# A change to a kernel

A Trainium2 kernel in Tile for eight cores. Each change is traced through the code before it is run; then its result is given, and at the end why.

## The inputs

From the reference program:

~~~python
kernel_name = 'mk_adaln_d1_jaxref_r4_297c4b'
~~~

The reference program's inputs, by name, type and shape, before any split over the cores:

~~~text
L0_attn_hidden_states: bfloat16 [2, 2048, 256]
L0_attn_ln_gamma: bfloat16 [256]
L0_attn_ln_beta: bfloat16 [256]
L0_attn_W_qkv: bfloat16 [768, 256]
L0_attn_b_qkv: bfloat16 [768]
L0_attn_W_out: bfloat16 [256, 256]
L0_attn_b_out: bfloat16 [256]
L0_ffn_gate_w: bfloat16 [8, 256]
L0_ffn_gate_b: bfloat16 [8]
L0_ffn_w1: bfloat16 [8, 256, 256]
L0_ffn_b1: bfloat16 [8, 256]
L0_ffn_w2: bfloat16 [8, 256, 256]
L0_ffn_b2: bfloat16 [8, 256]
L0_ffn_w3: bfloat16 [8, 256, 256]
L0_ffn_b3: bfloat16 [8, 256]
L0_c: bfloat16 [2, 256]
L0_wmod: bfloat16 [256, 1536]
~~~

## The kernel

This version passes the check below.

~~~python
import numpy as np
import concourse.bass as bass
import concourse.tile as tile
from concourse import mybir
from concourse.libnrt import (
    PhysicalAddress,
    get_dma_mask_from_physical,
    logical_to_physical_core_id,
)
from concourse.masks import make_identity
F32 = mybir.dt.float32
BF = mybir.dt.bfloat16
U32 = mybir.dt.uint32
ALU = mybir.AluOpType
ACTF = mybir.ActivationFunctionType
ET = mybir.EngineType
EPS = 1e-5
VW = 17
SLOT = 512 + 2 * 16 * VW
BLOCKS = [(0, 0, 128), (1, 0, 128), (2, 0, 128), (3, 0, 128)]
HALF, POS = (0, 1, 0, 1), (0, 0, 1, 1)
KEYS = [(0, 0), (0, 2), (0, 1), (1, 0), (1, 2), (0, 3), (2, 0), (2, 2), (3, 0), (3, 2)]
KEYS += [(d, t) for d in (1, 2, 3) for t in (1, 3)]
RATE = 0.75
def input_shard_spec():
    return {
        "L0_attn_hidden_states": ("core_a", ("core_b", "hbm"), None),
        "L0_c": ("core_a", None),
    }
def _phys(arm, r):
    chip = arm.logical - arm.logical % 8
    return logical_to_physical_core_id(chip + r, arm.node_id_4, trn_type="TRN2")
def _engines(mask, n, taken=0):
    mine = [e for e in range(16) if (mask & ~taken) >> e & 1][:n]
    assert len(mine) == n
    return sum(1 << e for e in mine)
def kernel(tc, ins, outs):
    nc = tc.nc
    V, S, P, T = nc.vector, nc.scalar, nc.gpsimd, nc.tensor
    g = lambda n: ins["L0_" + n]
    x_d, c_d, wmod_d = g("attn_hidden_states"), g("c"), g("wmod")
    out_d = outs[0]
    nb = len(BLOCKS)
    with (
        tc.sbuf_pool(name="sb", bufs=1) as sb,
        tc.sbuf_pool(name="wk", bufs=2) as wk,
        tc.psum_pool(name="ps", bufs=1) as ps,
    ):
        rot = [6, 7]
        def bank(k, shape, dt=F32, name="bk"):
            return ps.tile(shape, dt, offset=2048 * k, name=name)
        def otile(shape, dt=F32):
            rot.append(rot.pop(0))
            return bank(rot[-1], shape, dt, "o")
        res = sb.tile([128, 4, 256], BF, name="res")
        gbuf = sb.tile([128, 4, 8, 256], BF, name="gbuf")
        rslow = sb.tile([128, 4, 256], BF, name="rslow")
        gslow = sb.tile([128, 4, 8, 256], BF, name="gslow")
        rall = sb.tile([128, 4, 17], F32, name="rall")
        flag = sb.tile([128, 2], BF, name="flag")
        gflag = sb.tile([128, 8, 2], BF, name="gflag")
        ok = sb.tile([1, 1], mybir.dt.int32, name="ok")
        cc = sb.tile([128, 2], BF, name="cc")
        nc.scalar.dma_start(out=cc[:], in_=c_d[0].rearrange("(c p) -> p c", p=128))
        xt = sb.tile([128, 4, 256], BF, name="xt")
        xv = x_d[0].rearrange("(t p) f -> p t f", p=128)
        nc.sync.dma_start(out=xt[:, 0:2], in_=xv[:, 0:2])
        wm = sb.tile([128, 2, 512], BF, name="wm")
        wm2 = sb.tile([128, 2, 1024], BF, name="wm2")
        wmv = wmod_d[:, :].rearrange("(c p) n -> p c n", p=128)
        nc.sync.dma_start(out=wm[:], in_=wmv[:, :, 0:512])
        wqkv = sb.tile([128, 6, 256], BF, name="wqkv")
        wqv = g("attn_W_qkv")[:, :].rearrange("(n p) f -> p n f", p=128)
        nc.sync.dma_start(out=wqkv[:, 0:4], in_=wqv[:, 0:4])
        pcol = sb.tile([128, 10], BF, name="pcol")
        nc.sync.dma_start(out=pcol[:, 0:2], in_=g("attn_ln_gamma")[:].rearrange("(c p) -> p c", p=128))
        nc.sync.dma_start(out=xt[:, 2:4], in_=xv[:, 2:4])
        nc.sync.dma_start(out=wqkv[:, 4:6], in_=wqv[:, 4:6])
        nc.sync.dma_start(out=pcol[:, 2:4], in_=g("attn_ln_beta")[:].rearrange("(c p) -> p c", p=128))
        nc.sync.dma_start(out=pcol[:, 4:10], in_=g("attn_b_qkv")[:].rearrange("(c p) -> p c", p=128))
        tab = np.zeros((128, 14), np.float32)
        par = (np.arange(128) // 16) % 2
        tab[:, 0] = 0.25 * (par == 0)
        tab[:, 1] = 0.25 * (par == 1)
        tab[:, 2:10] = np.arange(8)
        for r in range(4):
            tab[32 * r : 32 * r + 32, 10 + r] = 1.0
        tab_d = nc.inline_tensor(tab)
        ct = sb.tile([128, 14], F32, name="ct")
        nc.sync.dma_start(ct[:], tab_d[:])
        nc.sync.dma_start(out=wm2[:], in_=wmv[:, :, 512:1536])
        wo = sb.tile([128, 2, 256], BF, name="wo")
        nc.sync.dma_start(out=wo[:], in_=g("attn_W_out")[:, :].rearrange("(n p) f -> p n f", p=128))
        rows = sb.tile([24, 256], BF, name="rows")
        nc.sync.dma_start(out=rows[0:8, :], in_=g("ffn_gate_w")[:, :])
        nc.sync.dma_start(out=rows[8:16, :], in_=g("ffn_b1")[:, :])
        nc.sync.dma_start(out=rows[16:24, :], in_=g("ffn_b2")[:, :])
        bo = sb.tile([128, 256], BF, name="bo")
        nc.sync.dma_start(out=bo[:], in_=g("attn_b_out")[:].partition_broadcast(128))
        gateb = sb.tile([128, 8], BF, name="gateb")
        nc.sync.dma_start(out=gateb[:], in_=g("ffn_gate_b")[:].partition_broadcast(128))
        b3 = sb.tile([8, 256], BF, name="b3")
        nc.sync.dma_start(out=b3[:], in_=g("ffn_b3")[:, :])
        w1 = sb.tile([128, 8, 2, 256], BF, name="w1")
        w2 = sb.tile([128, 8, 2, 256], BF, name="w2")
        w3 = sb.tile([128, 8, 2, 256], BF, name="w3")
        order = tc.manual_schedule(engines={ET.PE, ET.Activation, ET.DVE, ET.Pool})
        order.__enter__()
        warm = sb.tile([128, 1], F32, name="warm")
        V.memset(warm[:], 0.0)
        S.activation(warm[:], warm[:], ACTF.Exp)
        negsel = sb.tile([128, 16], F32, name="negsel")
        nhalf = sb.tile([128, 4], F32, name="nhalf")
        V.memset(nhalf[:], -0.5)
        idb = sb.tile([128, 128], BF, name="idb")
        make_identity(nc, idb[:])
        kvs = [[sb.tile([128, SLOT], BF, name=f"kv{d}{x}") for x in "ab"] for d in range(4)]
        def vslot(t):
            return t[:, 512:SLOT].rearrange("p (t h e) -> p t h e", t=2, h=16)
        for x in range(2):
            P.memset(vslot(kvs[0][x])[:, :, :, 16:17], 1.0)
        idf = sb.tile([128, 128], F32, name="idf")
        make_identity(nc, idf[:])
        def rstd(dst, var, sl=slice(0, 128)):
            n = dst.shape[1]
            P.tensor_scalar(dst, var, EPS, None, op0=ALU.add)
            P.tensor_tensor(dst, dst, nhalf[sl, 0:n], op=ALU.pow)
        mv = sb.tile([128, 4, 2], F32, name="mv")
        rs = sb.tile([128, 4], F32, name="rs")
        def ln_stats(dst_mv, src):
            st = wk.tile([128, 6], F32, name="st", bufs=4)
            V.bn_stats(out=st[:], in_=src)
            V.bn_aggr(out=dst_mv, in_=st[:])
        def xhat(t, dst):
            nm = sb.tile([128, 1], F32, name=f"nm{t}")
            P.tensor_scalar(nm[:], mv[:, t, 0:1], rs[:, t : t + 1], -1.0, op0=ALU.mult, op1=ALU.mult)
            S.activation(dst, xt[:, t, :], ACTF.Identity, bias=nm[:], scale=rs[:, t : t + 1])
        ln_stats(mv[:, 0, :], xt[:, 0, :])
        rstd(rs[:, 0:1], mv[:, 0:1, 1])
        ex = sb.tile([128, 2], F32, name="ex")
        S.activation(ex[:], cc[:], ACTF.Exp, scale=-1.0)
        V.tensor_scalar(ex[:], ex[:], 1.0, None, op0=ALU.add)
        V.reciprocal(ex[:], ex[:])
        sbc = sb.tile([128, 2, 2, 128], BF, name="sbc")
        V.tensor_tensor(sbc[:, 0], ex[:].unsqueeze(2).to_broadcast([128, 2, 128]),
                        cc[:].unsqueeze(2).to_broadcast([128, 2, 128]), op=ALU.mult)
        shi = sbc[:, 0, :, 0]
        ln_stats(mv[:, 1, :], xt[:, 1, :])
        rstd(rs[:, 1:2], mv[:, 1:2, 1])
        sa = sb.tile([128, 256], F32, name="sa")
        c1 = sb.tile([128, 256], F32, name="c1")
        pms = [bank(6, [128, 256], name="pm"), bank(7, [128, 256], name="pm")]
        for half in (1, 0):
            for k in range(2):
                T.matmul(pms[half][:], lhsT=sbc[:, 0, k, :], rhs=wm[:, k, half * 256 : half * 256 + 256], start=k == 0, stop=k == 1)
        V.tensor_scalar(c1[:], pms[1][:], 1.0, None, op0=ALU.add)
        S.copy(sa[:], pms[0][:])
        n1 = sb.tile([128, 256], F32, name="n1")
        wT = sb.tile([128, 2, 768], BF, name="wT")
        wTr = sb.tile([128, 2, 512], BF, name="wTr")
        pw = [bank(c, [128, 768], BF, "pw") for c in range(2)]
        for ns in ((0, 1, 2, 3), (4, 5)):
            for c in range(2):
                for n in ns:
                    T.transpose(pw[c][:, n * 128 : n * 128 + 128], wqkv[:, n, c * 128 : c * 128 + 128], idb[:])
        colsa = sb.tile([128, 10], F32, name="colsa")
        def weights():
            V.tensor_copy(colsa[:, 0:2], pcol[:, 0:2])
            for c in range(2):
                S.activation(wT[:, c, :], pw[c][:], ACTF.Copy, scale=colsa[:, c : c + 1])
        def raw():
            V.tensor_copy(colsa[:, 2:10], pcol[:, 2:10])
            for c in range(2):
                S.copy(wTr[:, c, 0:256], pw[c][:, 0:256])
        h = sb.tile([128, 4, 256], F32, name="h")
        ys = sb.tile([128, 4, 256], BF, name="ys")
        xnT = sb.tile([128, 2, 4, 128], BF, name="xnT")
        qp = sb.tile([128, 2, 4, 2, 128], BF, name="qp")
        qz = [sb.tile([128, 4, 2, 2, 128], BF, name=f"qz{t}") for t in range(4)]
        bqc = sb.tile([128, 2], F32, name="bqc")
        mv2s, rs2s = {}, {}
        tmps = {}
        def stats_a(t):
            tmps[t] = tmp = wk.tile([128, 256], F32, name="tmp")
            V.scalar_tensor_tensor(tmp[:], xt[:, t, :], mv[:, t, 0:1], c1[:], op0=ALU.subtract, op1=ALU.mult)
        def stats(t):
            V.scalar_tensor_tensor(h[:, t, :], tmps[t][:], rs[:, t : t + 1], sa[:], op0=ALU.mult, op1=ALU.add)
        def stats2(t):
            mv2s[t] = mv2 = wk.tile([128, 2], F32, name="mv2", bufs=4)
            rs2s[t] = rs2 = wk.tile([128, 1], F32, name="rs2", bufs=4)
            ln_stats(mv2[:], h[:, t, :])
            V.tensor_scalar(rs2[:], mv2[:, 1:2], EPS, None, op0=ALU.add)
            P.tensor_tensor(rs2[:], rs2[:], nhalf[:, 0:1], op=ALU.pow)
        def norm2(t):
            V.tensor_scalar(ys[:, t, :], h[:, t, :], mv2s[t][:, 0:1], rs2s[t][:], op0=ALU.subtract, op1=ALU.mult)
        turned = {}
        def turn(t):
            turned[t] = pt = bank(2 if t == 0 else 7, [128, 256], BF, "pt")
            for c in range(2):
                T.transpose(pt[:, c * 128 : c * 128 + 128], ys[:, t, c * 128 : c * 128 + 128], idb[:])
        def x_evac(t):
            V.tensor_copy(xnT[:, :, t, :], turned[t][:].rearrange("p (c q) -> p c q", c=2))
        def q_mm(t, pq):
            for n in range(2):
                for c in range(2):
                    T.matmul(pq[:, n * 128 : n * 128 + 128], lhsT=wT[:, c, n * 128 : n * 128 + 128],
                             rhs=xnT[:, c, t, :], start=c == 0, stop=c == 1)
        def q_evac(t, pq):
            for n in range(2):
                V.scalar_tensor_tensor(
                    qp[:, n, t], pq[:, n * 128 : n * 128 + 128].unsqueeze(1).to_broadcast([128, 2, 128]),
                    bqc[:, n : n + 1], ct[:, 0:2].unsqueeze(2).to_broadcast([128, 2, 128]),
                    op0=ALU.add, op1=ALU.mult)
        pkvs = {}
        def proj(t):
            if t == 0:
                pkvs["q"] = pq = bank(4, [128, 256], name="pq")
                q_mm(0, pq[:])
            if t == 0:
                pk, pv = bank(3, [128, 256], name="pk")[:], bank(5, [128, 256], name="pv")[:]
            else:
                pkv = bank((0, 5, 6, 6)[t], [128, 512], name="pkv")
                pk, pv = pkv[:, 0:256], pkv[:, 256:512]
            pkvs[t] = pk, pv
            for n in range(2):
                for c in range(2):
                    T.matmul(pk[:, n * 128 : n * 128 + 128], lhsT=wT[:, c, 256 + n * 128 : 384 + n * 128],
                             rhs=xnT[:, c, t, :], start=c == 0, stop=c == 1)
            for c in range(2):
                T.matmul(pv, lhsT=xnT[:, c, t, :], rhs=wT[:, c, 512:768], start=c == 0, stop=c == 1)
        def k_evac(t):
            (S.copy if t == 0 else V.tensor_copy)(kvs[0][HALF[t]][:, 0:512].rearrange("p (n q) -> p n q", n=2)[:, :, POS[t] * 128 : POS[t] * 128 + 128],
                          pkvs[t][0].rearrange("p (n q) -> p n q", n=2))
        def v_evac(t):
            (S.copy if t < 1 else V.tensor_copy)(
                vslot(kvs[0][HALF[t]])[:, POS[t], :, 0:16], pkvs[t][1].rearrange("p (h d) -> p h d", h=16))
        cctx = tc.collective(replica_groups=[list(range(8))], shared_outs=[k[:] for ks in kvs[1:] for k in ks] + [gbuf[:], gslow[:], gflag[:]], sems=9 + nb)
        cx = cctx.__enter__()
        def send(x):
            for arm in tc.SwitchCoreId([ET.Pool]):
                me = arm.logical % 8
                taken = 0
                for d in range(1, 4):
                    ph = _phys(arm, me ^ d)
                    m = _engines(get_dma_mask_from_physical(arm.pa.phys, ph), 5, taken)
                    taken |= m
                    pa = PhysicalAddress.from_phys(ph)
                    cx.remote_dma_fused([bass.RemoteDMATransfer(
                        dma_engine_mask=m, srcs=[kvs[0][x][:]],
                        dsts=[bass.Dst(kvs[d][x][:], rid=pa.rid, pnc=pa.pnc, write_sem=cx.sems[3 * x + d - 1].sem)])])
            for d in range(3):
                cx.wait_inc(cx.sems[3 * x + d], 5, acquire=[kvs[d + 1][x][:]])
        def slot(kt):
            d, t = KEYS[kt]
            return kvs[d][HALF[t]][:]
        def kpos(kt):
            return POS[KEYS[kt][1]]
        def kslot(n, kt):
            o = n * 256 + kpos(kt) * 128
            return slot(kt)[:, o : o + 128]
        cols = sb.tile([128, 2, 24], F32, name="cols")
        ga = sb.tile([128, 256], F32, name="ga")
        gb = sb.tile([128, 256], F32, name="gb")
        gbb = sb.tile([128, 256], BF, name="gbb")
        modc = sb.tile([128, 4], F32, name="modc")
        woT = sb.tile([128, 2, 256], BF, name="woT")
        boe = sb.tile([128, 256], F32, name="boe")
        base = sb.tile([128, 4, 256], F32, name="base")
        wtmp = sb.tile([128, 4, 2, 2, 32], BF, name="wtmp")
        ind = sb.tile([8, 8, 128], BF, name="ind")
        ones = sb.tile([128, 128], BF, name="ones")
        def setup():
            for w, nm in ((w1, "ffn_w1"), (w2, "ffn_w2"), (w3, "ffn_w3")):
                P.tensor_copy(w[0:1, 0, 0, 0:1], kvs[1][1][0:1, 0:1])
                nc.sync.dma_start(out=w[:], in_=g(nm)[:, :, :].rearrange("e (c p) o -> p e c o", p=128))
            sf = sb.tile([128, 2], F32, name="sf")
            V.tensor_tensor(sf[:], ex[:], cc[:], op=ALU.mult)
            V.tensor_tensor(sbc[:, 1], sf[:].unsqueeze(2).to_broadcast([128, 2, 128]), sbc[:, 0], op=ALU.subtract)
            for t in range(4):
                if t:
                    pq = otile([128, 256])
                    q_mm(t, pq[:])
                    q_evac(t, pq[:])
                    yield 0.8, -9
                for r in range(4):
                    V.tensor_scalar(qz[t][:, r], qp[:, :, t], ct[:, 10 + r : 11 + r], None, op0=ALU.mult)
                spread.add(t)
                yield 0.8, -9
            pm2 = otile([128, 2, 256])
            for i, off in enumerate((0, 768)):
                for k in range(4):
                    T.matmul(pm2[:, i], lhsT=sbc[:, k // 2, k % 2, :], rhs=wm2[:, k % 2, off : off + 256], start=k == 0, stop=k == 3)
            src = wk.tile([128, 2, 256], F32, name="gsrc", bufs=1)
            V.tensor_copy(src[:], pm2[:])
            sg = wk.tile([128, 2, 256], F32, name="sg", bufs=1)
            V.tensor_scalar(sg[:], src[:], 0.0, 2.0, op0=ALU.is_ge, op1=ALU.mult)
            V.tensor_scalar(sg[:], sg[:], -1.0, None, op0=ALU.add)
            V.scalar_tensor_tensor(src[:], src[:], -1.0, src[:], op0=ALU.mult, op1=ALU.max)
            for i, dst in enumerate((ga, gb)):
                V.scalar_tensor_tensor(dst[:], src[:, i], 0.25, sg[:, i], op0=ALU.max, op1=ALU.mult)
            yield 1.2, 0.3
            pv = otile([128, 2, 256], BF)
            for c in range(2):
                for n in range(2):
                    T.transpose(pv[:, c, n * 128 : n * 128 + 128], wqkv[:, 4 + n, c * 128 : c * 128 + 128], idb[:])
            V.tensor_copy(wTr[:, :, 256:512], pv[:])
            yield 1.2, 0.3
            woN = sb.tile([128, 2, 256], BF, name="woN")
            pw = otile([128, 2, 256], BF)
            for c in range(2):
                for n in range(2):
                    T.transpose(pw[:, c, n * 128 : n * 128 + 128], wo[:, n, c * 128 : c * 128 + 128], idb[:])
            V.tensor_copy(woN[:], pw[:])
            for i in range(4):
                V.tensor_copy(wtmp[:, i], wo[:, i % 2, :].rearrange("o (t r e) -> o r t e", t=2, r=4)[:, 2 * (i // 2) : 2 * (i // 2) + 2])
            yield 1.2, 0.3
            pbv = otile([128, 2])
            for n in range(2):
                for c in range(2):
                    T.matmul(pbv[:, n : n + 1], lhsT=wTr[:, c, 256 + n * 128 : 384 + n * 128], rhs=pcol[:, 2 + c : 3 + c],
                             start=c == 0, stop=c == 1)
            bvc = sb.tile([128, 2], F32, name="bvc")
            V.tensor_tensor(bvc[:], pbv[:], colsa[:, 8:10], op=ALU.add)
            bvb = sb.tile([128, 2, 128], BF, name="bvb")
            V.tensor_copy(bvb[:], bvc[:].unsqueeze(2).to_broadcast([128, 2, 128]))
            yield 0.6, -9
            pb = otile([128, 256])
            for c in range(2):
                T.matmul(pb[:], lhsT=bvb[:, c, :], rhs=woN[:, c, :], start=c == 0, stop=c == 1)
            V.tensor_tensor(boe[:], pb[:], bo[:], op=ALU.add)
            for t in range(4):
                P.tensor_tensor(base[:, t, :], h[:, t, :], boe[:], op=ALU.add)
                P.tensor_tensor(base[:, t, :], base[:, t, :], ga[:], op=ALU.mult)
                P.tensor_tensor(base[:, t, :], base[:, t, :], xt[:, t, :], op=ALU.add)
            yield 0.6, -9
            pw = otile([128, 2, 256], BF)
            for c in range(2):
                for n in range(2):
                    T.transpose(pw[:, c, n * 128 : n * 128 + 128], wtmp[:, 2 * c + n].rearrange("p a b c -> p (a b c)"), idb[:])
            V.tensor_tensor(woT[:], pw[:], ga[:].unsqueeze(1).to_broadcast([128, 2, 256]), op=ALU.mult)
            yield 0.6, -9
            pt = otile([128, 2, 24], BF)
            for c in range(2):
                T.transpose(pt[:, c, :], rows[:, c * 128 : c * 128 + 128], idb[0:24, 0:24])
            V.tensor_copy(cols[:], pt[:])
            yield 0.6, -9
            pc = otile([128, 4])
            for j in range(4):
                off = 256 + 128 * j
                for k in range(2):
                    T.matmul(pc[:, j : j + 1], lhsT=wm2[:, k, off : off + 128], rhs=shi[:, k : k + 1], start=k == 0, stop=k == 1)
            V.tensor_copy(modc[:, 0:2], pc[:, 0:2])
            V.tensor_scalar(modc[:, 2:4], pc[:, 2:4], 1.0, None, op0=ALU.add)
            V.tensor_copy(gbb[:], gb[:])
            V.tensor_copy(ind[:], idb[0:8, 0:8].unsqueeze(2).to_broadcast([8, 8, 128]))
            V.memset(ones[:], 1.0)
            V.tensor_tensor(b3[:], b3[:], gbb[0:8], op=ALU.mult)
            yield 0.6, -9
            for e in range(8):
                V.tensor_tensor(w3[:, e], w3[:, e], gbb[:].unsqueeze(1).to_broadcast([128, 2, 256]), op=ALU.mult)
                yield 0.6, -9
        sent = []
        def flush_out(b):
            blk, p0, nq = BLOCKS[b]
            od = out_d[:, :, :].rearrange("a (r b p) f -> b p (a r) f", r=4, p=128)
            nc.sync.dma_start(out=od[blk][p0 : p0 + nq], in_=gbuf[p0 : p0 + nq, blk])
        tail = []
        def finish(b):
            if slow:
                return
            blk, p0, nq = BLOCKS[b]
            sl = slice(p0, p0 + nq)
            if b == nb - 1:
                for k in range(2):
                    hs = slice(64 * k, 64 * k + 64)
                    inc = cx.remote_dma_broadcast_einops(
                        gbuf[hs, blk], res[hs, blk, :], remote_sem=cx.sems[(6 + b, 8 + nb)[k]], repeat="R p f -> S p R f")
                    cx.wait_inc(cx.sems[(6 + b, 8 + nb)[k]], inc, acquire=[gbuf[hs, blk]])
                flush_out(b - 1)
                return
            sent.append(cx.remote_dma_broadcast_einops(
                gbuf[sl, blk], res[sl, blk, :], remote_sem=cx.sems[6 + b], repeat="R p f -> S p R f"))
            if b:
                flush_out(b - 1)
            cx.wait_inc(cx.sems[6 + b], sent[b], acquire=[gbuf[sl, blk]])
        slow = []
        gated = set()
        def guard():
            cl = wk.tile([128, 68], F32, name="cl", bufs=1)
            flat = rall[:].rearrange("p a b -> p (a b)")
            c2 = wk.tile([128, 68], F32, name="c2", bufs=1)
            P.tensor_scalar(cl[:], flat, 1e-33, None, op0=ALU.is_ge)
            P.tensor_scalar(c2[:], flat, 1e30, None, op0=ALU.is_le)
            P.tensor_tensor(c2[:], cl[:], c2[:], op=ALU.mult)
            return c2
        def guard2(c2):
            V.tensor_reduce(flag[:, 0:1], c2[:], axis=mybir.AxisListType.X, op=ALU.min)
            P.tensor_copy(flag[:, 1:2], flag[:, 0:1])
            fsent = cx.remote_dma_broadcast_einops(
                gflag[:], flag[:], remote_sem=cx.sems[6 + nb], repeat="R p f -> S p R f")
            cx.wait_inc(cx.sems[6 + nb], fsent, acquire=[gflag[:]])
        def verdict():
            pf = otile([1, 16])
            T.matmul(pf[:], lhsT=ones[:, 0:1], rhs=gflag[:].rearrange("p a b -> p (a b)"), start=True, stop=True)
            return pf
        def verdict2(pf):
            okf = wk.tile([1, 1], F32, name="okf", bufs=1)
            V.tensor_reduce(okf[:], pf[:], axis=mybir.AxisListType.X, op=ALU.min)
            V.tensor_scalar(ok[:], okf[:], 127.5, None, op0=ALU.is_ge)
        def redo():
            slow.append(True)
            V.tensor_scalar(negsel[:], idb[:, 0:16], -1.0, None, op0=ALU.mult)
            V.tensor_tensor(negsel[:], negsel[:], idb[:, 16:32], op=ALU.subtract)
            nonlocal ctx
            for b, (t, p0, nq) in enumerate(BLOCKS):
                ctx = bank(5, [128, 512], name="ctx")
                V.memset(ctx[:], 0.0)
                sl = slice(p0, p0 + nq)
                m = wk.tile([128, 16], F32, name="rowmax")
                part = wk.tile([128, 8], F32, name="part")
                for hd in range(16):
                    n, r, par_ = hd // 8, hd % 8 // 2, hd % 2
                    for s in range(8):
                        sp = bank(s % 4, [128, 256], name="smax")
                        T.matmul(sp[sl], lhsT=qz[t][:, r, n, par_, sl], rhs=kvs[s // 2][s % 2][:, n * 256 : n * 256 + 256],
                                 start=True, stop=True)
                        V.tensor_reduce(part[sl, s : s + 1], sp[sl], axis=mybir.AxisListType.X, op=ALU.max)
                    V.tensor_reduce(m[sl, hd : hd + 1], part[sl], axis=mybir.AxisListType.X, op=ALU.max)
                mp = wk.tile([128, 128], BF, name="mparts")
                V.memset(mp[:], 0.0)
                V.tensor_copy(mp[sl, 0:16], m[sl])
                V.tensor_tensor(m[sl], m[sl], mp[sl, 0:16], op=ALU.subtract)
                V.tensor_copy(mp[sl, 16:32], m[sl])
                mt = otile([128, 128], BF)
                T.transpose(mt[:], mp[:], idb[:])
                mz = wm2[:].rearrange("p a (b c) -> p (a b) c", c=128)
                for hd in range(16):
                    V.tensor_scalar(mz[:, hd, 0:nq], mt[:, sl], negsel[:, hd : hd + 1], None, op0=ALU.mult)
                for kt in range(16):
                    pts = []
                    for r in range(4):
                        sp = bank(r, [128, 4 * nq], name="sslow")
                        for n in range(2):
                            T.matmul(sp[:, n * 2 * nq : (n + 1) * 2 * nq].rearrange("p (a q) -> p a q", a=2),
                                     lhsT=kslot(n, kt), rhs=qz[t][:, r, n, :, sl], start=True, stop=False)
                            T.matmul(sp[:, n * 2 * nq : (n + 1) * 2 * nq].rearrange("p (a q) -> p a q", a=2),
                                     lhsT=ones[:], rhs=mz[:, 8 * n + 2 * r : 8 * n + 2 * r + 2, 0:nq], start=False, stop=True)
                        pt = wk.tile([128, 1536], BF, name="pt", bufs=6)
                        S.activation(pt[:, 0 : 4 * nq], sp[:], ACTF.Exp)
                        pts.append(pt)
                    for r in range(4):
                        for ii in range(4):
                            hd = 8 * (ii // 2) + 2 * r + ii % 2
                            T.matmul(ctx[32 * ii : 32 * ii + VW, r * nq : r * nq + nq],
                                     lhsT=vslot(slot(kt))[:, kpos(kt), hd, :], rhs=pts[r][:, ii * nq : ii * nq + nq],
                                     start=kt == 0 and r == 0, stop=kt == 15, skip_group_check=True)
                for _ in post(b):
                    pass
                for _ in side.pop():
                    pass
            inc = 0
            for blk in range(4):
                inc += cx.remote_dma_broadcast_einops(
                    gslow[:, blk], rslow[:, blk, :], remote_sem=cx.sems[7 + nb], repeat="R p f -> S p R f")
            cx.wait_inc(cx.sems[7 + nb], inc, acquire=[gslow[:]])
            od = out_d[:, :, :].rearrange("a (r b p) f -> b p (a r) f", r=4, p=128)
            for blk in range(4):
                nc.sync.dma_start(out=od[blk], in_=gslow[:, blk])
        kept, early = [], []
        def keep(n):
            if tail and not slow:
                if not kept:
                    kept.append(bank(2, [128, 512], name="keep"))
                for _ in range(n):
                    T.matmul(kept[0][:], lhsT=idb[:], rhs=w1[:, 0].rearrange("p a b -> p (a b)"),
                             start=True, stop=True)
        def post(b):
            blk, p0, nq = BLOCKS[b]
            sl = slice(p0, p0 + nq)
            cT = early[0] if early and not slow else wk.tile([128, 4, 128], BF, name="cT")
            r0 = 2 if early and not slow else 0
            src = ctx[:, 0 : 4 * nq].rearrange("p (r q) -> p r q", r=4)
            V.tensor_copy(cT[:, r0:, 0:nq], src[:, r0:])
            keep(3)
            yield 0.6, 0.1
            tp = otile([128, 16, 32], BF)
            for r in range(4):
                T.transpose(tp[sl, 4 * r : 4 * r + 4, :].rearrange("p a b -> p (a b)"), cT[:, r, 0:nq], idb[:])
            rden = rall[:, blk, 0:16]
            V.reciprocal(rden[sl], tp[sl, :, 16])
            cn = wk.tile([128, 16, 16], BF, name="cn")
            V.tensor_tensor(cn[sl], tp[sl, :, 0:16], rden[sl].unsqueeze(2).to_broadcast([nq, 16, 16]), op=ALU.mult)
            keep(4)
            yield 0.6, 0.2
            tp2 = otile([128, 2, 128], BF)
            cnf = cn[sl].rearrange("p a b -> p (a b)")
            for c in range(2):
                T.transpose(tp2[:, c, 0:nq], cnf[:, c * 128 : c * 128 + 128], idb[sl, sl])
            cnT = wk.tile([128, 2, 128], BF, name="cnT")
            V.tensor_copy(cnT[:, :, 0:nq], tp2[:, :, 0:nq])
            keep(2)
            yield 0.2, 0.2
            ao = otile([128, 256])
            for c in range(2):
                T.matmul(ao[sl], lhsT=cnT[:, c, 0:nq], rhs=woT[:, c, :], start=c == 0, stop=c == 1)
            x1 = wk.tile([128, 256], F32, name="x1", bufs=4)
            V.tensor_tensor(x1[sl], ao[sl], base[sl, blk, :], op=ALU.add)
            mv = wk.tile([128, 2], F32, name="mvp")
            st = wk.tile([128, 6], F32, name="stp")
            V.bn_stats(out=st[sl], in_=x1[sl])
            V.bn_aggr(out=mv[sl], in_=st[sl])
            rs = rall[:, blk, 16:17]
            V.tensor_scalar(rs[sl], mv[sl, 1:2], EPS, None, op0=ALU.add)
            P.tensor_tensor(rs[sl], rs[sl], nhalf[sl, 0:1], op=ALU.pow)
            yield 0.9, 1.9
            keep(8)
            if b == nb - 1 and not slow:
                c2 = guard()
            z = wk.tile([128, 256], F32, name="z")
            V.tensor_scalar(z[sl], x1[sl], mv[sl, 0:1], rs[sl], op0=ALU.subtract, op1=ALU.mult)
            h2f = wk.tile([128, 2, 128], F32, name="h2f")
            h2 = wk.tile([128, 2, 128], BF, name="h2", bufs=4)
            zts = []
            for c in range(2):
                zt = otile([128, 128])
                T.transpose(zt[:, 0:nq], z[sl, c * 128 : c * 128 + 128], idf[sl, sl])
                if tail and not slow:
                    zts.append(zt)
                    if c:
                        S.activation(h2[:, 1, :], zt[:], ACTF.Identity, scale=modc[:, 3:4], bias=modc[:, 1:2])
                    else:
                        V.tensor_scalar(h2[:, 0, :], zt[:], modc[:, 2:3], modc[:, 0:1], op0=ALU.mult, op1=ALU.add)
                else:
                    V.tensor_scalar(h2f[:, c, 0:nq], zt[:, 0:nq], modc[:, 2 + c : 3 + c], modc[:, c : c + 1],
                                    op0=ALU.mult, op1=ALU.add)
            if zts:
                for c in range(2):
                    V.tensor_scalar(h2f[:, c, :], zts[c][:], modc[:, 2 + c : 3 + c], modc[:, c : c + 1],
                                    op0=ALU.mult, op1=ALU.add)
            else:
                V.tensor_copy(h2[:, :, 0:nq], h2f[:, :, 0:nq])
            cw = wk.tile([128, 8], F32, name="cw", bufs=4)
            cwT = wk.tile([8, 128], BF, name="cwT", bufs=4)
            def gate_a():
                lgp = otile([128, 8])
                for c in range(2):
                    T.matmul(lgp[sl], lhsT=h2f[:, c, 0:nq], rhs=cols[:, c, 0:8], start=c == 0, stop=c == 1)
                lg = wk.tile([128, 8], F32, name="lg")
                V.tensor_tensor(lg[sl], lgp[sl], gateb[sl], op=ALU.add)
                mx = wk.tile([128, 8], F32, name="mx")
                V.max(out=mx[sl], in_=lg[sl])
                ix = wk.tile([128, 8], U32, name="ix")
                V.max_index(out=ix[sl], in_max=mx[sl], in_values=lg[sl])
                ixf = wk.tile([128, 2], F32, name="ixf")
                V.tensor_copy(ixf[sl], ix[sl, 0:2])
                nm = wk.tile([128, 1], F32, name="nm")
                V.tensor_scalar(nm[sl], mx[sl, 0:1], -1.0, None, op0=ALU.mult)
                return lg, nm, ixf
            def gate_b(lg, nm, ixf):
                pe = wk.tile([128, 8], F32, name="pe")
                den = wk.tile([128, 1], F32, name="den")
                S.activation(pe[sl], lg[sl], ACTF.Exp, bias=nm[sl], accum_out=den[sl])
                return pe, den, ixf
            def gate2(pe, den, ixf):
                V.reciprocal(den[sl], den[sl])
                m2 = wk.tile([128, 8], F32, name="m2")
                P.tensor_scalar(cw[sl], ct[sl, 2:10], ixf[sl, 0:1], pe[sl, 0:1], op0=ALU.is_equal, op1=ALU.mult)
                P.tensor_scalar(m2[sl], ct[sl, 2:10], ixf[sl, 1:2], pe[sl, 1:2], op0=ALU.is_equal, op1=ALU.mult)
                cwb = wk.tile([128, 8], BF, name="cwb")
                P.tensor_tensor(cw[sl], cw[sl], m2[sl], op=ALU.add)
                P.tensor_scalar(cw[sl], cw[sl], den[sl], None, op0=ALU.mult)
                P.tensor_copy(cwb[sl], cw[sl])
                return cwb
            def bias3(cwb):
                cwp = otile([8, 128], BF)
                T.transpose(cwp[:, 0:nq], cwb[sl], idb[sl, sl])
                (S.copy if tail and not slow else V.tensor_copy)(cwT[:, 0:nq], cwp[:, 0:nq])
            if tail:
                side.append(ffn(b, h2, x1, cw, cwT))
            yield 1.2, 0.7
            ga_ = gate_a()
            if not tail:
                side.append(ffn(b, h2, x1, cw, cwT))
                ready[side[-1]] = max(clock["dve"], clock["t"] + 0.3) + 0.5
            yield 0.7, 0.5
            gt = gate_b(*ga_)
            yield 0.1, 0.6
            cwb = gate2(*gt)
            if b == nb - 1 and not slow:
                guard2(c2)
            yield 0.1, 1.0
            for _ in range(6 if tail and not slow else 0):
                yield 0, 0
            bias3(cwb)
            keep(2)
            gated.add((bool(slow), b))
            yield 0.2, 0
        def ffn(b, h2, x1, cw, cwT):
            blk, p0, nq = BLOCKS[b]
            sl = slice(p0, p0 + nq)
            acc = wk.tile([128, 256], F32, name="acc", bufs=2)
            ep = 256 // nq
            count = [0]
            def layer(p, w, src, bcol):
                po = otile([128, ep, 2, nq])
                for j in range(ep):
                    for o in range(2):
                        for c in range(2):
                            T.matmul(po[:, j, o, :], lhsT=w[:, p * ep + j, c, o * 128 : o * 128 + 128],
                                     rhs=src(j)[:, c, 0:nq], start=c == 0, stop=c == 1)
                dst = wk.tile([128, ep, 2, nq], BF, name="hid", bufs=6)
                count[0] += 1
                for j in range(ep):
                    for o in range(2):
                        bias = cols[:, o, bcol + p * ep + j : bcol + p * ep + j + 1]
                        if tail and count[0] % 2:
                            S.activation(dst[:, j, o, :], po[:, j, o, :], ACTF.Relu, bias=bias)
                        else:
                            V.tensor_scalar(dst[:, j, o, :], po[:, j, o, :], bias, 0.0, op0=ALU.add, op1=ALU.max)
                return dst
            def layer3(e, srcs):
                po = otile([128, 2, 256])
                for j in range(2):
                    for c in range(2):
                        T.matmul(po[sl, j], lhsT=srcs[j][:, c, :], rhs=w3[:, e + j, c, :], start=c == 0, stop=c == 1)
                for j in range(2):
                    dst = (rslow if slow else res)[sl, blk, :] if e + j == 7 else acc[sl]
                    V.scalar_tensor_tensor(dst, po[sl, j], cw[sl, e + j : e + j + 1], acc[sl], op0=ALU.mult, op1=ALU.add)
            h1, hh2 = {}, {}
            np_ = 8 // ep
            if tail and not slow and b == nb - 1:
                for p in range(np_):
                    h1[p] = layer(p, w1, lambda j: h2[:], 8)
                    yield 0, 0
                for p in range(4):
                    hh2[p] = layer(p, w2, lambda j: h1[p][:, j], 16)
                    yield 0, 0
                while (bool(slow), b) not in gated:
                    yield 0, 0
                cwbc = wk.tile([128, 8, 128], BF, name="cwbc", bufs=1)
                for k in range(2):
                    pcw = otile([128, 4, 128])
                    for e in range(4):
                        T.matmul(pcw[:, e], lhsT=ind[:, 4 * k + e, :], rhs=cwT[:], start=True, stop=True)
                    S.copy(cwbc[:, 4 * k : 4 * k + 4], pcw[:])
                keep(2)
                pz = bank(5, [128, 256], name="pz")
                T.matmul(pz[:], lhsT=cwT[:], rhs=b3[:], start=True, stop=False)
                for p in range(np_):
                    hs = wk.tile([128, 2, 2, 128], BF, name="hs", bufs=4)
                    V.tensor_tensor(hs[:], hh2[p][:], cwbc[:, 2 * p : 2 * p + 2].unsqueeze(2).to_broadcast([128, 2, 2, 128]), op=ALU.mult)
                    if p == 0:
                        pf = verdict()
                    elif p == 3:
                        verdict2(pf)
                    for j in range(2):
                        for c in range(2):
                            T.matmul(pz[:], lhsT=hs[:, j, c, :], rhs=w3[:, 2 * p + j, c, :], start=False,
                                     stop=(p, j, c) == (3, 1, 1))
                V.tensor_tensor(res[:, blk, :], pz[:], x1[:], op=ALU.add)
                finish(b)
                return
            for p in range(np_ + 2):
                if p < np_:
                    h1[p] = layer(p, w1, lambda j: h2[:], 8)
                    yield 1.04, -9
                if 1 <= p < np_ + 1:
                    hh2[p - 1] = layer(p - 1, w2, lambda j: h1[p - 1][:, j], 16)
                    yield 1.04, -9
                while p == 2 and (bool(slow), b) not in gated:
                    yield 0, -9
                if p == 2:
                    pz = otile([128, 256])
                    T.matmul(pz[sl], lhsT=cwT[:, 0:nq], rhs=b3[:], start=True, stop=True)
                    V.tensor_tensor(acc[sl], pz[sl], x1[sl], op=ALU.add)
                    yield 0.5, -9
                if 2 <= p:
                    for k in range(0, ep, 2):
                        layer3((p - 2) * ep + k, [hh2[p - 2][:, k], hh2[p - 2][:, k + 1]])
                        yield 0.9, -9
                    if b == nb - 1 and not slow and p == 3:
                        verdict()
            finish(b)
        jobs = []
        for b, (t, p0, nq) in enumerate(BLOCKS):
            w = 128 // nq
            jobs += [(b, tuple(range(kt, kt + w)), r) for kt in range(0, 16, w) for r in range(4)]
        units = []
        for b in range(nb):
            mine = [j for j in jobs if j[0] == b]
            while mine:
                n = 2 if len(units) % 2 or len(mine) in (2, 4) else 3
                units.append(mine[:n])
                mine = mine[n:]
        spread = set()
        side, chain = [setup()], []
        def qk(u, js, dense):
            sp = bank(3 * (u % 2), [128, 1024 if u % 2 else 1536], name="sp")
            cur = [[] for _ in js]
            for jj, (b, kts, r) in enumerate(js):
                t, p0, nq = BLOCKS[b]
                for k, kt in enumerate(kts):
                    for n in range(2):
                        o = jj * 512 + k * 4 * nq + n * 2 * nq
                        dst = sp[:, o : o + 2 * nq].rearrange("p (a q) -> p a q", a=2)
                        if dense and t in spread:
                            cur[jj].append((dst, kslot(n, kt), qz[t][:, r, n, :, p0 : p0 + nq]))
                        else:
                            cur[jj].append((dst, kslot(n, kt)[32 * r : 32 * r + 32, :],
                                            qp[32 * r : 32 * r + 32, n, t, :, p0 : p0 + nq]))
            for m in range(max(len(c) for c in cur)):
                for c in cur:
                    if m < len(c):
                        T.matmul(c[m][0], lhsT=c[m][1], rhs=c[m][2], start=True, stop=True)
            return sp
        def pvm(js, pt):
            for jj, (b, kts, r) in enumerate(js):
                t, p0, nq = BLOCKS[b]
                for k, kt in enumerate(kts):
                    for ii in range(4):
                        hd = 8 * (ii // 2) + 2 * r + ii % 2
                        o = jj * 512 + k * 4 * nq + ii * nq
                        T.matmul(ctx[32 * ii : 32 * ii + VW, r * nq : r * nq + nq],
                                 lhsT=vslot(slot(kt))[:, kpos(kt), hd, :], rhs=pt[:, o : o + nq],
                                 start=kt == 0 and r == 0, stop=kt == 15, skip_group_check=True)
                if kts[-1] == 15 and r == 3:
                    gen = post(b)
                    chain.append(gen)
                    advance(gen, chain)
                    return True
        ready, clock = {}, {"t": 0.0, "dve": 0.0}
        def advance(gen, queue):
            print("STEP", round(clock["t"],2), round(clock["dve"],2), gen.__name__, gen.gi_frame.f_locals.get("b"), clock.get("u"))
            w = next(gen, None)
            if w is None:
                queue.remove(gen)
                return False
            cost, lat = w
            clock["dve"] = max(clock["dve"], clock["t"] + 0.3) + cost
            ready[gen] = clock["dve"] + lat
            return True
        clock["c"] = 0.0
        def chain_step():
            if chain and ready.get(chain[0], 0) <= clock["t"]:
                advance(chain[0], chain)
        def ffn_active():
            return side and side[0].__name__ == "ffn" and ready.get(side[0], 0) <= clock["t"]
        def step(u):
            chain_step()
            setting = side and side[0].__name__ == "setup"
            clock["c"] = min(clock["c"] + (1.0 if setting or u >= 84 else RATE), 2.0)
            if side and ready.get(side[0], 0) <= clock["t"] and clock["c"] >= 1.0:
                clock["c"] -= 1.0
                if not advance(side[0], side) and side:
                    advance(side[0], side)
        pend = []
        def unit(u):
            clock["u"] = u
            js = units[u]
            dense = (u > 7 and u % 2 == 1) or (u > 7 and not ffn_active() and (u % 4 == 0 or u > 98))
            sp = qk(u, js, dense)
            pt = wk.tile([128, 1536], BF, name="pt", bufs=6)
            n = 512 * len(js)
            S.activation(pt[:, 0:n], sp[:, 0:n], ACTF.Exp)
            if u > 3:
                chain_step()
            if u % 2 == 0 and u > 4:
                while len(pend) > 1:
                    if pvm(*pend.pop(0)):
                        break
                clock["t"] += 0.6
            if u > 3:
                step(u)
            clock["t"] += 0.44 * n / 512 + 0.05 - (0.6 if u % 2 == 0 and u > 4 else 0)
            pend.append((js, pt))
        pb0 = bank(7, [128, 2], name="pb0")
        idt = bank(6, [128, 512], name="idt")
        def idle(n):
            for _ in range(n):
                T.matmul(idt[:], lhsT=idb[:], rhs=wm[:, 0, :], start=True, stop=True)
        stats_a(0)
        weights()
        stats(0)
        stats2(0)
        xhat(1, n1[:])
        raw()
        ln_stats(mv[:, 2, :], xt[:, 2, :])
        rstd(rs[:, 2:3], mv[:, 2:3, 1])
        norm2(0)
        P.tensor_tensor(n1[:], n1[:], c1[:], op=ALU.mult)
        P.tensor_tensor(h[:, 1, :], n1[:], sa[:], op=ALU.add)
        idle(6)
        turn(0)
        ln_stats(mv[:, 3, :], xt[:, 3, :])
        x_evac(0)
        for n in range(2):
            for c in range(2):
                T.matmul(pb0[:, n : n + 1], lhsT=wTr[:, c, n * 128 : n * 128 + 128], rhs=pcol[:, 2 + c : 3 + c],
                         start=c == 0, stop=c == 1)
        proj(0)
        stats_a(2)
        stats(2)
        stats2(2)
        rstd(rs[:, 3:4], mv[:, 3:4, 1])
        V.tensor_tensor(bqc[:], pb0[:], colsa[:, 4:6], op=ALU.add)
        q_evac(0, pkvs["q"][:])
        k_evac(0)
        v_evac(0)
        idle(3)
        unit(0)
        norm2(2)
        turn(2)
        stats2(1)
        x_evac(2)
        proj(2)
        stats_a(3)
        norm2(1)
        turn(1)
        k_evac(2)
        unit(1)
        stats(3)
        x_evac(1)
        v_evac(2)
        stats2(3)
        send(0)
        proj(1)
        unit(2)
        k_evac(1)
        norm2(3)
        turn(3)
        v_evac(1)
        unit(3)
        x_evac(3)
        proj(3)
        k_evac(3)
        v_evac(3)
        send(1)
        ctx = bank(5, [128, 512], name="ctx")
        V.memset(ctx[:], 0.0)
        for u in range(4, len(units)):
            unit(u)
        rot[:] = [6, 7, 0, 1, 3, 4]
        print("TAILSIDE", len(chain), len(side), clock)
        tail.append(True)
        for p in pend[:-1]:
            pvm(*p)
        assert all(r > 1 for _, _, r in pend[-1][0])
        early.append(wk.tile([128, 4, 128], BF, name="cT"))
        V.tensor_copy(early[0][:, 0:2], ctx[:, 0:256].rearrange("p (r q) -> p r q", r=2))
        keep(3)
        pvm(*pend[-1])
        while chain or side:
            for queue in (chain, side):
                for gen in queue[:2] if queue is chain else queue[:1]:
                    advance(gen, queue)
        order.__exit__(None, None, None)
        okv = nc.values_load(ok[0:1, 0:1], min_val=0, max_val=1)
        with tc.If(okv == 0) as cmp:
            redo()
        with cmp.Else():
            od = out_d[:, :, :].rearrange("a (r b p) f -> b p (a r) f", r=4, p=128)
            for k, eng in enumerate((nc.sync, nc.scalar)):
                hs = slice(64 * k, 64 * k + 64)
                eng.dma_start(out=od[3][hs], in_=gbuf[hs, 3])
        cctx.__exit__(None, None, None)
~~~

## The check

Each version is built for the chip and then run in the instruction-level simulator with its race detector on. The run must end, and the outputs must be finite and agree with the reference within bounds. A version can fail by a data race, a semaphore race, a deadlock, NaN or inf, wrong values, a read of memory that it has not written, or a refusal by the build. The simulator fills memory that was never written with NaN and refuses most reads of bytes that still belong to an earlier tile. Tile gives a tile its slot at its first write; tiles of one tag take their slots in the order in which the code first writes them, while other ready work may be reordered; a deadlock over slots is found when the kernel is built.

## Change 1, to the kernel above

~~~diff
--- before.py
+++ after.py
@@ -18,9 +18,9 @@
 VW = 17
 SLOT = 512 + 2 * 16 * VW
 BLOCKS = [(0, 0, 128), (1, 0, 128), (2, 0, 128), (3, 0, 128)]
-HALF, POS = (0, 1, 0, 1), (0, 0, 1, 1)
-KEYS = [(0, 0), (0, 2), (0, 1), (1, 0), (1, 2), (0, 3), (2, 0), (2, 2), (3, 0), (3, 2)]
-KEYS += [(d, t) for d in (1, 2, 3) for t in (1, 3)]
+HALF, POS = (0, 0, 1, 1), (0, 1, 0, 1)
+KEYS = [(0, 0), (0, 1), (0, 2), (0, 3)]
+KEYS += [(d, t) for x in (0, 2) for d in (1, 2, 3) for t in (x, x + 1)]
 RATE = 0.75
 def input_shard_spec():
     return {
@@ -689,7 +689,7 @@
         for b in range(nb):
             mine = [j for j in jobs if j[0] == b]
             while mine:
-                n = 2 if len(units) % 2 or len(mine) in (2, 4) else 3
+                n = 2 if len(units) % 2 or not units or len(mine) in (2, 4) else 3
                 units.append(mine[:n])
                 mine = mine[n:]
         spread = set()
@@ -798,38 +798,38 @@
                 T.matmul(pb0[:, n : n + 1], lhsT=wTr[:, c, n * 128 : n * 128 + 128], rhs=pcol[:, 2 + c : 3 + c],
                          start=c == 0, stop=c == 1)
         proj(0)
-        stats_a(2)
-        stats(2)
-        stats2(2)
-        rstd(rs[:, 3:4], mv[:, 3:4, 1])
         V.tensor_tensor(bqc[:], pb0[:], colsa[:, 4:6], op=ALU.add)
         q_evac(0, pkvs["q"][:])
         k_evac(0)
         v_evac(0)
-        idle(3)
+        stats2(1)
+        rstd(rs[:, 3:4], mv[:, 3:4, 1])
+        stats_a(2)
         unit(0)
+        unit(1)
+        norm2(1)
+        turn(1)
+        stats(2)
+        x_evac(1)
+        proj(1)
+        stats2(2)
+        k_evac(1)
+        unit(2)
+        v_evac(1)
+        send(0)
+        stats_a(3)
         norm2(2)
         turn(2)
-        stats2(1)
+        stats(3)
         x_evac(2)
         proj(2)
-        stats_a(3)
-        norm2(1)
-        turn(1)
+        stats2(3)
         k_evac(2)
-        unit(1)
-        stats(3)
-        x_evac(1)
+        unit(3)
         v_evac(2)
-        stats2(3)
-        send(0)
-        proj(1)
-        unit(2)
-        k_evac(1)
+        unit(4)
         norm2(3)
         turn(3)
-        v_evac(1)
-        unit(3)
         x_evac(3)
         proj(3)
         k_evac(3)
@@ -837,7 +837,7 @@
         send(1)
         ctx = bank(5, [128, 512], name="ctx")
         V.memset(ctx[:], 0.0)
-        for u in range(4, len(units)):
+        for u in range(5, len(units)):
             unit(u)
         rot[:] = [6, 7, 0, 1, 3, 4]
         print("TAILSIDE", len(chain), len(side), clock)
~~~

### Trace

1. Hunks in order.
   - HALF/POS: tiles 0,1 now sit in half 0 at positions 0,1; tiles 2,3 in half 1. KEYS gets local tiles 0..3, then remote half 0, then remote half 1. Touches kvs indexing.
   - Unit builder: the first unit has 2 jobs instead of 3.
   - Prologue: tile order becomes 0,1,2,3; `idle(3)` is removed; `send(0)` follows `v_evac(1)`; `unit(4)` now stands before `norm2(3)`, `turn(3)`, `proj(3)` and `send(1)`. Touches banks 0-7, tags tmp, pt, mv2, and kvs.
   - Main loop starts at 5.

2. KEYS count: 4 + 2·3·2 = 16, each (d,t) once. Remote keys 4..9 are (1,0),(1,1),(2,0),(2,1),(3,0),(3,1), all half 0; keys 10..15 are half 1. `redo` reads whole slots and uses `kslot`, so it follows the same map.

3. Units for block 0: u0 = kt0 r0,1; u1 = kt0 r2,3; u2 = kt1 r0-2; u3 = kt1 r3 and kt2 r0; u4 = kt2 r1-3; u5 = kt3 r0,1. Is each K written first? `k_evac(0)` precedes unit 0, `k_evac(1)` precedes unit 2, `k_evac(2)` precedes unit 3, and `k_evac(3)` precedes unit 5. All are ordered. The final unit must satisfy `r > 1`: block 0 uses 2,2,3,2,3,..., and the rule with `len(mine) in (2, 4)` ends a block on jobs r=2,3 or with a short last slice; 64−2 = 62 alternates 2,3, leaving 2 after twelve pairs, which is taken whole. Later blocks end in 2 through the same rule or by 4 → 2,2 unless the remainder is 3; a remainder of 3 would be r1,2,3. Block 0 takes 1+24+1 = 26 units, so block 1 starts even: 3,2 twelve times leaves 4, then 2,2, again 26 units. Blocks 2 and 3 repeat this. The last unit holds r=2,3, so the assert holds.

4. PSUM order. Bank 3 (pk) and bank 4 (pq) are read by `k_evac(0)` and `q_evac(0)` before unit 1 writes banks 3-4. Bank 5: `v_evac(0)` precedes `proj(1)`, and `v_evac(1)` precedes ctx. Bank 6: `v_evac(2)` precedes `proj(3)`. Bank 7: the bqc read of pb0 precedes `turn(1)`; each x_evac precedes the next turn. No accessor of an old tile follows the first write of its successor, so no slot cycle appears here.

5. Statistics: tile 1 gets h from the Pool path through n1, and `stats2(1)` comes later. `stats_a(2)`, `stats(2)`, `stats2(2)` and `norm2(2)` stand in order. rs[:,3] is computed before `stats(3)`. The tag tmp has 2 buffers for three uses, with tile 0's use finished. Closed.

6. `send(0)` sends kvs[0][0], which holds tiles 0 and 1 with K and V evacuated. `send(1)` sends half 1 after `v_evac(3)`. The payloads are complete.

7. What else does the moved `unit(4)` execute? `if u > 3: step(u)` is true for u=4. In `step`, side[0] is setup, so `setting` is true and clock["c"] becomes min(0+1.0, 2.0) = 1.0. The test `clock["c"] >= 1.0` passes, with `ready.get(side[0], 0)` equal to 0. `advance` therefore runs setup to its first yield inside unit 4.

8. That first piece begins `P.tensor_copy(w[0:1, 0, 0, 0:1], kvs[1][1][0:1, 0:1])` for w1, w2 and w3. Who writes kvs[1][1]? The local memset covers only `kvs[0][x]`, the ones column. The only producer is a peer's `send(1)`, and the local acquisition is `cx.wait_inc(cx.sems[3 * x + d], 5, acquire=[kvs[d + 1][x][:]])` with x=1, d=0. That wait sits in `send(1)`, now after unit 4. In the old text unit 4 came after `send(1)`, so the copy followed the wait.

9. Could another wait cover it? Pool has passed `send(0)`, whose waits are sems 0..2 and acquire only half 0. Pool is manually scheduled in code order, so the copy issues before the local send and wait for half 1. The peer's `send(1)` follows its own tile 3 projection and its own early copy, so on near-symmetric cores the bytes have had no write when the copy reads them. The read is also unordered against the peer's remote write: the peer needs only this core's half 0, sent before the copy. A race is thus possible as well, but the unwritten read comes earlier in time.

10. Remaining places: the first setup piece uses no otile, so banks 6 and 7 stay undisturbed before `turn(3)` and `proj(3)`. qz[0] reads qp tile 0, already evacuated. The w DMAs overwrite the copied element, so the value itself would not reach the output; the read remains illegal.

11. Forecast: failure at the Pool copy from kvs[1][1], read before any peer has delivered half 1 and before the acquiring wait. An unwritten read ranks first; a report of a race between that read and the remote write is the runner-up.

Verdict before the run: it reads memory that it has not written, or goes out of bounds (chance of passing: 5 in 100).

### Result

The version read memory that it had not written, or went out of bounds.

~~~text
concourse.bass_interp.WorkerFailure: Worker process crashed during simulation: 4 (exit code 1)
Worker 4 raised RuntimeError: Attempt to read data for sbuf tensor kv1b_161 (id: 36) accessed memory that's uninitialized
~~~

## Trying a fix

Steps 7 to 9 found this: `kv1b_161` in the message is `kvs[1][1]`, and worker 4 read it uninitialized through the Pool copy of setup. A repair must start setup after `send(1)`; the guard before `step(u)` does so and leaves `unit(4)` moved.

~~~diff
--- before.py
+++ after.py
@@ -770,5 +770,5 @@
                         break
                 clock["t"] += 0.6
-            if u > 3:
+            if u > 4:
                 step(u)
             clock["t"] += 0.44 * n / 512 + 0.05 - (0.6 if u % 2 == 0 and u > 4 else 0)
~~~

Setup now begins in unit 5, after the wait declared in `send(1)`, so the Pool copies wait for the peer's half 1. The new risk is that every setup piece comes about one unit later. Counting the pieces puts `woT`, `base` and `cols` near unit 22, ahead of block 0's `post` past unit 25, and `qp` for tile 1 near unit 6. A second fault hidden by the early crash remains the larger doubt. Chance of passing: 85 in 100.

The patched version passed the check.

The run confirms that the reported read is gone and that nothing hidden behind it failed; the patched version was not run on a chip. The patch cures the fault and keeps `unit(4)` moved. It gives up setup's first piece beside `unit(4)`. "A repair must start setup after `send(1)`" is too strong: only the three Pool copies in that piece need to follow the wait, so moving their loop to a later piece is another place.

## Why change 1 failed

The deciding rule is a settled fact about the tool: by default `wait_inc` executes nothing and holds no engine. It binds this core's later accesses of the buffers in `acquire=`, not those that stand earlier in the code. In the passing kernel the copies were safe because `unit(4)` followed `send(1)`.

By the code, a chip's results would not suffer from this read: each copied element is overwritten by the following `nc.sync.dma_start(out=w[:]`. Not run on a chip.

The trace in hindsight. The forecast was right, and steps 7 and 8 decided it by following `step(u)` into setup's first piece.

Step 9 has two false reasons. "Pool has passed `send(0)`, whose waits are sems 0..2": `wait_inc` holds no engine, so Pool passes no wait for sems 0..2 there and issues none for half 1 after the copy. "the peer needs only this core's half 0": the peer's `send(1)` sources only its own `kvs[0][1]`, which holds none of this core's half 0.

The unit recount holds: 26 units per block, 104 in all, the last with r=2,3.

The failing run settles that the copy came before the delivery. The second fault named in step 9, the read racing the peer's remote write, was not reported; the patched version lacks it, since the copies there follow the acquire.

To carry over. When a prologue is reordered around a unit that also advances a background generator, trace what that generator touches first, and check that each remotely written buffer it reads is acquired by a `wait_inc` earlier in the code.
